# A change to a kernel

A Trainium2 kernel in raw Bass. Each change is traced through the code before it is run; then its result is given, and at the end why.

## The inputs

From the reference program:

~~~python
kernel_name = 'mk_vit_tower_cls_d1_tok_img1024_r4_459782'
~~~

The reference program's inputs, by name, type and shape:

~~~text
x: float32 [16, 96, 96, 3]
cls_tok: float32 [1, 1, 256]
L0_tok_W_proj: float32 [256, 768]
L0_tok_b_proj: float32 [256]
L0_tok_pos_emb: float32 [36, 256]
L0_attn_W_qkv: float32 [256, 768]
L0_attn_b_qkv: float32 [768]
L0_attn_W_out: float32 [256, 256]
L0_attn_b_out: float32 [256]
L0_ffn_w_red: float32 [256, 16]
L0_ffn_wg: float32 [8, 16]
L0_ffn_w1: float32 [8, 256, 1024]
L0_ffn_b1: float32 [8, 1024]
L0_ffn_w2: float32 [8, 1024, 256]
L0_ffn_b2: float32 [8, 256]
~~~

## The kernel

This version passes the check below. Parts that the changes do not touch are left out, as marked.

~~~python
from contextlib import ExitStack
import numpy as np
import concourse.bass as bass
from concourse import mybir
ALU = mybir.AluOpType
ACT = mybir.ActivationFunctionType
F32 = mybir.dt.float32
BF16 = mybir.dt.bfloat16
U32 = mybir.dt.uint32
I32 = mybir.dt.int32
AX = mybir.AxisListType
B, PATCHES, D, HEADS, DH = 16, 36, 256, 16, 16
S = PATCHES + 1
T = B * S
P = 128
NT = -(-T // P)
TP = NT * P
TAIL = T - (NT - 1) * P
PD = 768
KE = PD // P
KD = D // P
HH = HEADS // KD
HS = HH * S
PAIRS = B // 2
UNITS = PAIRS * KD
ROW_B = 64
ROWS = ROW_B + S
GH = 3
CH = -(-HH // GH)
GS = GH * S
VW = DH + 1
VI = HEADS * VW
E, F = 8, 1024
FT = F // P
SLOTS = E * P
OVF = (T + E * (P - 1)) // P - E
RING = 4
EPS = 1e-5
FAR = 4096.0
NOROW = 1024
_F = {}
# ... lines 42 to 47 left out
NF = _at
_B = {}
# ... lines 50 to 53 left out
NB = _at
PROJ_AT = {2 * (-(-min(P * (j + 1), T) // (2 * S)) - 1) + 1 + 4: j for j in range(NT)}
STEPS = max(PROJ_AT) + 4
def constants():
    cf = np.zeros((P, NF), np.float32)
    p = np.arange(P)
    def put(name, v):
        a, b = _F[name]
        cf[:, a:b] = v
# ... lines 63 to 76 left out
    def putb(name, v):
        a, b = _B[name]
        cb[:, a:b] = v
    putb("ident", np.eye(P)[:, :ROW_B])
    causal = np.where(np.arange(S)[None] <= p[:, None], 0.0, -1e30)
    putb("causal", np.tile(causal, (1, HH)))
    putb("ones", 1.0)
    putb("before", p[:, None] < p[None])
    putb("token", np.stack([tok // 8, tok % 8, np.ones_like(tok)], -1).reshape(P, -1))
    sel = np.zeros((S + 1, TP), np.float32)
    t = np.arange(T)
    sel[t % S, t] = 1.0
    sel[S, t] = t % S > 0
    return cf, cb.astype(np.dtype("bfloat16")), sel
def vit_tower(nc, embed_in, table, w_qkv, b_qk, b_v, w_out, b_out, wg, w_red_t, w1, b1, w2, b2,
              cf_d, cb_d, sel_d, out):
    ctx = ExitStack()
    with ctx:
        def sb(name, shape, dt=F32):
            return ctx.enter_context(nc.sbuf_tensor(name, shape, dt))
        def sem(name):
            return ctx.enter_context(nc.semaphore(name))
        hz_d = nc.dram_tensor("hz_scratch", [TP, 2 * D], F32, kind="Internal").ap()
        cf = sb("cf", [P, NF])
        cb = sb("cb", [P, NB], BF16)
        def C(name):
            a, b = _F[name]
            return cf[:, a:b]
        def CB(name):
            a, b = _B[name]
            return cb[:, a:b]
        ident = C("ident")
        sel = sb("sel", [S + 1, TP])
        tab = sb("tab", [S + 1, D])
        wqkv = sb("wqkv", [P, KD, 3 * D])
        wout = sb("wout", [P, KD, D])
        bqk = sb("bqk", [P, 2 * KD])
# ... lines 114 to 126 left out
        G = sb("G", [P, KD, E])
        early = sb("early", [P, KE * (TP + D)])
        emb = early[:, :].rearrange("p (k n) -> p k n", k=KE)
        vbd = early[0:GS, 0:B * VI + VW]
        h = sb("h", [P, NT, D])
        xnt = sb("xnt", [P, KD, TP])
# ... lines 133 to 152 left out
        hz = sb("hz", [P, NT, 2 * D])
        xn = hz[:, :, D:2 * D]
# ... lines 155 to 174 left out
        NTILE = E + OVF
# ... lines 176 to 194 left out
        def late(n):
            at[0] += n
            return early[:, at[0] - n:at[0]]
        rows = late(RING * 2 * D).rearrange("p (r n) -> p r n", r=RING)
        gt = late(2 * FT * P).rearrange("p (b f n) -> p b f n", b=2, f=FT)
        xt = late(2 * KD * P).rearrange("p (b k n) -> p b k n", b=2, k=KD)
        yout = late(2 * D).rearrange("p (b n) -> p b n", b=2)
        ysum = sb("ysum", [P, 2, D])
        w1s = sb("w1s", [P, RING, KD, F])
        w2s = sb("w2s", [P, RING, FT, D])
        thrice = [w[:, RING - 1, :, :].rearrange("p a b -> p (a b)")[:, 0:B * GS] for w in (w1s, w2s)]
        ps = ctx.enter_context(nc.psum_tensor("ps", [P, 8, 512], F32))
        BS, BP, BO, BV, BZ = 0, 2, 4, 6, 7
        cum = ps[:, 5, 64:64 + NT * E].rearrange("p (j e) -> p j e", e=E)
        cntp = ps[:, 5, 112:112 + E]
        lgp = [ps[:, bank, 320:320 + NT * E].rearrange("p (j e) -> p j e", e=E) for bank in (BZ, BV)]
        EARLY = 2
        infp = ps[:, 4, 128:128 + 6 * (E + OVF)].rearrange("p (t c) -> p t c", c=6)
        names = """loaded_sel loaded_tab loaded_cf loaded_cb loaded_wqkv loaded_wout loaded_bqk
            loaded_bv loaded_bout loaded_b1 loaded_b2 loaded_wg loaded_wred
            embedded h_saved veps_ready rstd_ready xn_ready xnt_ps xnt_ready thrice_ready
            wg_sq wg_norm wgn_ready wgnt_ps wgnt_ready g_ps g_ready bqs_ready
            qk_ps k_ready q_ready kbd_dve kbd_act v_zeroed v_ps v_ready pads_ready
            scores_ps shifted_ready probs_ready probst_ps probst_ready o_ps o_ready ot_ps ot_ready
            hb_ready proj_ps veps2_ready rstd2_ready h2_ready z_ready zt_ps zt_ready logits_ps
            hz_stored hot_ready low_ready elow_ready cum_ps info_ready place_ready info_ps slots_ready
            xt_ps xt_ready hidden_ps gelu_ready y_ps y_ready
            meta_ready oplace_ready oinfo_ps oslots_ready
            dve_chain""".split()
        q = {n: sem(n) for n in names}
        loaded_emb = [sem(f"loaded_emb{k}") for k in range(KE)]
        loaded_w = [sem(f"loaded_w{r}") for r in range(RING)]
        scattered = [sem(f"scattered{b}") for b in range(2)]
        gathered = [sem(f"gathered{r}") for r in range(RING)]
        block = ctx.enter_context(nc.Block())
        def used_columns(ap):
            return ap.rearrange("p (a s) -> p a s", a=2)[:, :, 0:S]
        def tile_of(t):
            b1t = b1s[:, t, :] if t < E else b1o[:, t - E, :]
            b2t = b2s[:, t, :] if t < E else b2o[:, t - E, :]
            return t % RING, b1t, b2t
        @block.sync
        def _(sp):
            for k in range(KE):
                sp.dma_start(emb[:, k, :], embed_in[k]).then_inc(loaded_emb[k], 16)
            sp.dma_start(wqkv[:, :, :], w_qkv.rearrange("(k p) n -> p k n", p=P)).then_inc(q["loaded_wqkv"], 16)
            sp.dma_start(wout[:, :, :], w_out.rearrange("(k p) n -> p k n", p=P)).then_inc(q["loaded_wout"], 16)
            def load_expert(t):
                r = t % RING
                if t >= RING:
                    sp.wait_ge(q["y_ps"], t - RING + 1)
                sp.dma_start(w1s[:, r, :, :], w1[t].rearrange("(k p) f -> p k f", p=P)).then_inc(loaded_w[r], 16)
                sp.dma_start(w2s[:, r, :, :], w2[t].rearrange("(k p) d -> p k d", p=P)).then_inc(loaded_w[r], 16)
            for t in range(RING - 1):
                load_expert(t)
            for j in range(NT):
                if j == 2:
                    sp.wait_ge(q["v_ps"], PAIRS)
                    load_expert(RING - 1)
                sp.wait_ge(q["z_ready"], j + 1)
                sp.dma_start(hz_d[j * P:(j + 1) * P, :], hz[:, j, :]).then_inc(q["hz_stored"], 16)
            for t in range(RING, E):
                load_expert(t)
            sp.wait_ge(q["meta_ready"], 1)
            n = sp.value_load(meta[0:1, OVF:OVF + 1], min_val=0, max_val=OVF)
            for i in range(OVF):
                with sp.If(n > i):
                    e = sp.value_load(meta[0:1, i:i + 1], min_val=0, max_val=E - 1)
                    r = (E + i) % RING
                    sp.wait_ge(q["y_ps"], E + i - RING + 1)
                    sp.dma_start(w1s[:, r, :, :],
                                 w1[bass.ds(e, 1)].rearrange("o (k p) f -> p (o k) f", p=P)).then_inc(loaded_w[r], 16)
                    sp.dma_start(w2s[:, r, :, :],
                                 w2[bass.ds(e, 1)].rearrange("o (k p) d -> p (o k) d", p=P)).then_inc(loaded_w[r], 16)
                    sp.dma_start(b1o[:, i, :],
                                 b1[bass.ds(e, 1)].rearrange("o p f -> p (o f)")).then_inc(loaded_w[r], 16)
                    sp.dma_start(b2o[:, i, :], b2[bass.ds(e, 1)].partition_broadcast(P).rearrange("p o d -> p (o d)"))\
                      .then_inc(loaded_w[r], 16)
            for b in range(2):
                sp.wait_ge(scattered[b], 16 * E // 2)
        @block.scalar
        def _(act):
# ... lines 277 to 281 left out
            act.dma_start(cb[:, :], cb_d).then_inc(q["loaded_cb"], 16)
            act.dma_start(bqk[:, :], b_qk).then_inc(q["loaded_bqk"], 16)
            act.dma_start(bv[:, :], b_v).then_inc(q["loaded_bv"], 16)
            act.dma_start(bout[:, :], b_out.partition_broadcast(P)).then_inc(q["loaded_bout"], 16)
            act.dma_start(b1s[:, :, :], b1.rearrange("e p f -> p e f")).then_inc(q["loaded_b1"], 16)
            act.dma_start(b2s[:, :, :], b2.partition_broadcast(P)).then_inc(q["loaded_b2"], 16)
            for j in range(NT):
                act.wait_ge(q["embedded"], j + 1)
                nc.scalar.activation(h[:, j, :], ps[:, j, 0:D], ACT.Copy).then_inc(q["h_saved"], 1)
            for j in range(NT):
                act.wait_ge(q["xnt_ps"], j + 1)
                nc.scalar.activation(xnt[:, :, j * P:(j + 1) * P],
                                     ps[:, 5 + 2 * (j % 2), 0:KD * P].rearrange("p (k n) -> p k n", k=KD),
                                     ACT.Copy).then_inc(q["xnt_ready"], 1)
            act.wait_ge(q["xnt_ready"], NT)
            for k in range(KD):
                nc.scalar.activation(thrice[k].rearrange("p (b r s) -> p b r s", r=GH, s=S),
                                     xnt[:, k, 0:T].rearrange("p (b s) -> p b s", s=S).unsqueeze(2)
                                     .to_broadcast([P, B, GH, S]), ACT.Copy).then_inc(q["thrice_ready"], 1)
            act.wait_ge(q["bqs_ready"], 1)
            act.wait_ge(q["pads_ready"], 1)
            for c in range(KD):
                act.wait_ge(q["qk_ps"], KD + c + 1)
                nc.scalar.activation(qt[:, c, 0:T].rearrange("p (a n) -> p a n", a=2),
                                     ps[:, 2 + 2 * c:4 + 2 * c, 0:T // 2],
                                     ACT.Identity, bias=bqs[:, c:c + 1], scale=DH ** -0.5).then_inc(q["q_ready"], 1)
            act.wait_ge(q["k_ready"], 2)
            act.wait_ge(q["loaded_cf"], 16)
            for hd in range(5, HH):
                nc.scalar.activation(kbd[:, 1, :, hd, :], kt[:, 1, :].rearrange("p (b s) -> p b s", s=S), ACT.Copy,
                                     scale=C("kmask")[:, hd:hd + 1]).then_inc(q["kbd_act"], 1)
            act.wait_ge(q["loaded_bv"], 16)
            zj = 0
            for i in range(STEPS):
# ... lines 316 to 320 left out
                if 0 <= i - 1 < UNITS:
                    u = i - 1
                    act.wait_ge(q["probst_ps"], u + 1)
                    if u >= 2:
                        act.wait_ge(q["o_ps"], u - 1)
                    nc.scalar.activation(probst[:, u % 2, :], ps[0:GS, BP + u % 2, 0:CH * ROWS], ACT.Copy)\
                        .then_inc(q["probst_ready"], 1)
                if 0 <= i - 3 < UNITS:
                    u = i - 3
                    pair, c = u // 2, u % 2
                    act.wait_ge(q["ot_ps"], u + 1)
                    src = used_columns(ps[:, BO + u % 2, 320:320 + 2 * ROW_B])
                    nc.scalar.activation(ot[:, c, pair * 2 * S:(pair + 1) * 2 * S].rearrange("p (a s) -> p a s", a=2),
                                         src, ACT.Identity, bias=bv[:, c:c + 1]).then_inc(q["ot_ready"], 1)
                if i - 2 in PROJ_AT:
# ... lines 336 to 339 left out
                    nc.scalar.activation(zt[:, j % 2, :, :],
                                         ps[:, BZ, 0:KD * P].rearrange("p (k n) -> p k n", k=KD),
                                         ACT.Copy).then_inc(q["zt_ready"], 1)
            act.wait_ge(q["low_ready"], 1)
            nc.scalar.activation(elow[:, :, :], low[:, :, :], ACT.Exp).then_inc(q["elow_ready"], 1)
            act.wait_ge(q["loaded_b1"], 16)
            def gelu(t):
                b1t = tile_of(t)[1]
                if t >= 2:
                    act.wait_ge(q["y_ps"], t - 1)
                for f in range(FT):
                    if f % 4 == 0:
                        act.wait_ge(q["hidden_ps"], 2 * t + f // 4 + 1)
                    nc.scalar.activation(gt[:, t % 2, f, :],
                                         ps[:, 2 * (t % 2) + f // 4, (f % 4) * P:(f % 4 + 1) * P],
                                         ACT.Gelu, bias=b1t[:, f:f + 1]).then_inc(q["gelu_ready"], 1)
# ... lines 356 to 359 left out
            for i in range(OVF):
                with act.If(n > i):
                    act.wait_ge(loaded_w[i % RING], 32 * 2 + 64)
                    gelu(E + i)
        @block.tensor
        def _(pe):
            pe.wait_ge(q["wgn_ready"], 1)
            nc.tensor.transpose(ps[0:16, BZ, 0:E], wgn[:, :], ident[0:E, 0:E]).then_inc(q["wgnt_ps"], 1)
            pe.wait_ge(q["wgnt_ready"], 1)
            pe.wait_ge(q["loaded_wred"], 16)
# ... lines 370 to 376 left out
            for j in range(NT):
                nc.tensor.matmul(ps[:, j, 0:D], sel[:, j * P:(j + 1) * P], tab[:, :], start=True, stop=False)
            def embed(k, j):
                return nc.tensor.matmul(ps[:, j, 0:D], emb[:, k, j * P:(j + 1) * P], emb[:, k, TP:TP + D],
                                        start=False, stop=(k == KE - 1))
            for k in range(KE - 3):
# ... lines 383 to 387 left out
            for j in range(NT):
                for k in range(KE - 3, KE):
                    m = embed(k, j)
                m.then_inc(q["embedded"], 1)
            def turn_normalised(j):
                pe.wait_ge(q["xn_ready"], j + 1)
                if j >= 2:
                    pe.wait_ge(q["xnt_ready"], j - 1)
                for k in range(KD):
                    m = nc.tensor.transpose(ps[:, 5 + 2 * (j % 2), k * P:(k + 1) * P], xn[:, j, k * P:(k + 1) * P], ident)
                m.then_inc(q["xnt_ps"], 1)
            HALF = T // 2
            for j in range(-(-HALF // P)):
                turn_normalised(j)
            pe.wait_ge(q["loaded_wqkv"], 16)
            pe.wait_ge(q["h_saved"], NT)
            pe.wait_ge(q["g_ready"], 1)
            pe.wait_ge(q["xnt_ready"], -(-HALF // P))
            for a in range(2):
                for n, (col, bank) in enumerate(((D, 0), (D + P, 6), (0, 2), (P, 4))):
                    for k in range(KD):
                        m = nc.tensor.matmul(ps[:, bank + a, 0:HALF], wqkv[:, k, col:col + P],
                                             xnt[:, k, a * HALF:(a + 1) * HALF], start=(k == 0), stop=(k == KD - 1))
                    if a:
                        m.then_inc(q["qk_ps"], 1)
                if a == 0:
                    for j in range(-(-HALF // P), NT):
                        turn_normalised(j)
                    pe.wait_ge(q["xnt_ready"], NT)
            def values(pair):
                if pair >= 1:
                    pe.wait_ge(q["v_ready"], pair)
                else:
                    pe.wait_ge(q["k_ready"], 2)
                    pe.wait_ge(q["thrice_ready"], KD)
                for a in range(2):
                    t0 = (2 * pair + a) * GS
                    for k in range(KD):
                        lhs = thrice[k][:, t0:t0 + GS]
                        m = nc.tensor.matmul(ps[0:GS, BV, a * D:(a + 1) * D], lhs, wqkv[:, k, 2 * D:3 * D],
                                             start=(k == 0), stop=(k == KD - 1))
                m.then_inc(q["v_ps"], 1)
            def scores(u):
                pair, c = u // 2, u % 2
                bank = BS + u % 2
                if u < 2:
                    pe.wait_ge(q["q_ready"], u + 1)
                    pe.wait_ge(q["kbd_dve"], (HH, HH + 5)[u])
                    if u:
                        pe.wait_ge(q["kbd_act"], HH - 5)
                else:
                    pe.wait_ge(q["shifted_ready"], u - 1)
                for a, w in ((0, ROW_B), (1, S)):
                    t0 = (2 * pair + a) * S
                    nc.tensor.matmul(ps[a * ROW_B:a * ROW_B + w, bank, 0:HS], qt[:, c, t0:t0 + w],
                                     kbd[:, c, 2 * pair + a, :, :].rearrange("p h s -> p (h s)"), start=True, stop=False)
                for a, w in ((0, ROW_B), (1, S)):
                    m = nc.tensor.matmul(ps[a * ROW_B:a * ROW_B + w, bank, 0:HS], CB("ident")[0:S, 0:w],
                                         CB("causal")[0:S, :], start=False, stop=True)
                m.then_inc(q["scores_ps"], 1)
            def transposed(u):
                pe.wait_ge(q["probs_ready"], u + 1)
                if u >= 2:
                    pe.wait_ge(q["probst_ready"], u - 1)
                for g in range(CH):
                    m = nc.tensor.transpose(ps[0:GS, BP + u % 2, g * ROWS:(g + 1) * ROWS],
                                            probs[:, u % 2, g * GS:(g + 1) * GS], ident[0:ROWS, 0:ROWS])
                m.then_inc(q["probst_ps"], 1)
            def attend(u):
                pair, c = u // 2, u % 2
                pe.wait_ge(q["probst_ready"], u + 1)
                pe.wait_ge(q["v_ready"], pair + 1)
                if u >= 2:
                    pe.wait_ge(q["ot_ready"], u - 1)
                for g in range(CH):
                    col = 2 * pair * VI + (c * HH + g * GH) * VW
                    rhs = early[0:GS, col:col + 2 * VI].rearrange("p (a n) -> p a n", a=2)[:, :, 0:GH * VW]
                    dst = ps[0:ROWS, BO + u % 2, 0:2 * CH * GH * VW].rearrange("p (a n) -> p a n", a=2)
                    m = nc.tensor.matmul(dst[:, :, g * GH * VW:(g + 1) * GH * VW],
                                         probst[:, u % 2, g * ROWS:(g + 1) * ROWS], rhs, start=True, stop=True)
                m.then_inc(q["o_ps"], 1)
            def turned(u):
                pe.wait_ge(q["o_ready"], u + 1)
                nc.tensor.transpose(ps[:, BO + u % 2, 320:320 + ROWS], o[:, u % 2, :], ident[0:ROWS, 0:ROWS])\
                    .then_inc(q["ot_ps"], 1)
            pe.wait_ge(q["loaded_cb"], 16)
            pe.wait_ge(q["pads_ready"], 1)
            values(0)
            for i in range(STEPS):
                if i < UNITS:
                    scores(i)
                    if i % 2 == 0 and i // 2 + 1 < PAIRS:
                        values(i // 2 + 1)
                if 0 <= i - 1 < UNITS:
                    transposed(i - 1)
                if 0 <= i - 2 < UNITS:
                    attend(i - 2)
                if 0 <= i - 3 < UNITS:
                    turned(i - 3)
                if i - 3 in PROJ_AT:
                    j = PROJ_AT[i - 3]
                    pe.wait_ge(q["zt_ready"], j + 1)
                    if j == EARLY:
                        pe.wait_ge(q["v_ready"], PAIRS)
                    for k in range(KD):
                        m = nc.tensor.matmul(lgp[j >= EARLY][:, j, :], zt[:, j % 2, k, :], G[:, k, :],
                                             start=(k == 0), stop=(k == KD - 1))
                    m.then_inc(q["logits_ps"], 1)
                if i - 2 in PROJ_AT:
                    j = PROJ_AT[i - 2]
                    pe.wait_ge(q["z_ready"], j + 1)
                    for k in range(KD):
                        m = nc.tensor.transpose(ps[:, BZ, k * P:(k + 1) * P],
                                                hz[:, j, D + k * P:D + (k + 1) * P], ident)
                    m.then_inc(q["zt_ps"], 1)
                if i in PROJ_AT:
                    j = PROJ_AT[i]
                    if j == 0:
                        pe.wait_ge(q["loaded_wout"], 16)
                    else:
                        pe.wait_ge(q["zt_ready"], j)
                    pe.wait_ge(q["ot_ready"], i - 3)
                    for k in range(KD):
                        m = nc.tensor.matmul(ps[:, BZ, 0:D], ot[:, k, j * P:(j + 1) * P], wout[:, k, :],
                                             start=(k == 0), stop=(k == KD - 1))
                    m.then_inc(q["proj_ps"], 1)
            pe.wait_ge(q["hot_ready"], 1)
            hot_flat = hotb[:, :, :].rearrange("p j e -> p (j e)")
            nc.tensor.matmul(cum.rearrange("p j e -> p (j e)"), CB("before"), hot_flat, start=True, stop=False)
            for i in range(NT - 1):
                m = nc.tensor.matmul(cum[:, i + 1:NT, :], CB("ones"),
# ... lines 519 to 523 left out
            def slot_info(t, c):
                for j in range(NT):
                    m = nc.tensor.matmul(infp[:, t, :], place[:, j, c:c + P], info[:, j, :],
                                         start=(j == 0), stop=(j == NT - 1))
                return m
# ... lines 529 to 534 left out
            def turn_rows(t):
                pe.wait_ge(gathered[t % RING], 16 * (t // RING + 1))
                if t >= 2:
                    pe.wait_ge(q["xt_ready"], t - 1)
                for k in range(KD):
                    m = nc.tensor.transpose(ps[:, 6 + t % 2, k * P:(k + 1) * P],
                                            rows[:, t % RING, D + k * P:D + (k + 1) * P], ident)
                m.then_inc(q["xt_ps"], 1)
            def hidden(t):
                r = t % RING
                pe.wait_ge(loaded_w[r], 32 * (t // RING + 1) + (32 if t >= E else 0))
                pe.wait_ge(q["xt_ready"], t + 1)
                if t >= 2:
# ... lines 548 to 555 left out
            def down(t):
                r = t % RING
                if t >= 2:
                    pe.wait_ge(q["y_ready"], t - 1)
                for f in range(FT):
                    pe.wait_ge(q["gelu_ready"], FT * t + f + 1)
                    m = nc.tensor.matmul(ps[:, 4 + t % 2, 0:D], gt[:, t % 2, f, :], w2s[:, r, f, :],
                                         start=(f == 0), stop=(f == FT - 1))
                m.then_inc(q["y_ps"], 1)
# ... lines 565 to 587 left out
        def _(dve):
            chain = [0]
            def link(ins):
                chain[0] += 1
                ins.then_inc(q["dve_chain"], 1)
                dve.wait_ge(q["dve_chain"], chain[0])
            V = nc.vector
# ... lines 595 to 599 left out
            link(V.reciprocal(wgv[:, 3:4], wgv[:, 2:3]))
            V.tensor_scalar(wgn[:, :], wgs[:, :], wgv[:, 3:4], None, ALU.mult).then_inc(q["wgn_ready"], 1)
            dve.wait_ge(q["loaded_bqk"], 16)
            V.tensor_scalar(bqs[:, :], bqk[:, 0:KD], DH ** -0.5, None, ALU.mult).then_inc(q["bqs_ready"], 1)
            def norm_stats(src, st, m, ve, j, signal):
                link(V.bn_stats(st[:, j, :], src))
                link(V.bn_aggr(m[:, j, :], st[:, j, :]))
                V.tensor_scalar(ve[:, j:j + 1], m[:, j, 1:2], EPS, None, ALU.add).then_inc(signal, 1)
            def norm_apply(dst, src, m, rs, j):
                return V.tensor_scalar(dst, src, m[:, j, 0:1], rs[:, j:j + 1], ALU.subtract, ALU.mult)
            dve.wait_ge(q["wgnt_ps"], 1)
            V.tensor_copy(wgnt[:, :], ps[0:16, BZ, 0:E]).then_inc(q["wgnt_ready"], 1)
            dve.wait_ge(q["g_ps"], 1)
            V.tensor_copy(G[:, :, :], ps[:, BZ, 16:16 + KD * E].rearrange("p (k e) -> p k e", e=E))\
                .then_inc(q["g_ready"], 1)
            for j in range(NT + 1):
                if j < NT:
                    dve.wait_ge(q["h_saved"], j + 1)
                    norm_stats(h[:, j, :], stats, mv, veps, j, q["veps_ready"])
                if j:
                    dve.wait_ge(q["rstd_ready"], j)
                    norm_apply(xn[:, j - 1, :], h[:, j - 1, :], mv, rstd, j - 1).then_inc(q["xn_ready"], 1)
            for c in range(KD):
                dve.wait_ge(q["qk_ps"], c + 1)
                V.tensor_scalar(kt[:, c, :].rearrange("p (a n) -> p a n", a=2), ps[:, 6 * c:6 * c + 2, 0:T // 2],
                                bqk[:, KD + c:KD + c + 1], None, ALU.add).then_inc(q["k_ready"], 1)
                dve.wait_ge(q["k_ready"], c + 1)
                for hd in range(HH if c == 0 else 5):
                    V.tensor_scalar(kbd[:, c, :, hd, :], kt[:, c, :].rearrange("p (b s) -> p b s", s=S),
                                    C("kmask")[:, hd:hd + 1], None, ALU.mult).then_inc(q["kbd_dve"], 1)
            def values(pair):
                if pair == 0:
                    dve.wait_ge(q["v_zeroed"], 2)
                dve.wait_ge(q["v_ps"], pair + 1)
                V.tensor_tensor(
                    vbd[:, 2 * pair * VI:2 * (pair + 1) * VI].rearrange("p (h w) -> p h w", w=VW)[:, :, 0:DH],
                    ps[0:GS, BV, :].rearrange("p (h w) -> p h w", w=DH),
                    C("vmask")[0:GS, :].unsqueeze(2).to_broadcast([GS, 2 * HEADS, DH]), ALU.mult).then_inc(q["v_ready"], 1)
            values(0)
            for i in range(STEPS):
                if i < UNITS:
                    s3 = ps[0:ROWS, BS + i % 2, 0:HS].rearrange("p (h s) -> p h s", s=S)
                    dve.wait_ge(q["scores_ps"], i + 1)
                    link(V.tensor_reduce(negmax[:, i % 2, :], s3, AX.X, ALU.max, negate=True))
                    if i >= 2:
                        dve.wait_ge(q["probs_ready"], i - 1)
                    V.tensor_tensor(shifted[:, i % 2, :].rearrange("p (h s) -> p h s", s=S), s3,
                                    negmax[:, i % 2, :].unsqueeze(2).to_broadcast([ROWS, HH, S]), ALU.add)\
                        .then_inc(q["shifted_ready"], 1)
                    if i % 2 == 0 and i // 2 + 1 < PAIRS:
                        values(i // 2 + 1)
                if 0 <= i - 2 < UNITS:
                    u = i - 2
                    o4 = ps[0:ROWS, BO + u % 2, 0:2 * CH * GH * VW].rearrange("p (a h w) -> p a h w", a=2, w=VW)
                    dve.wait_ge(q["o_ps"], u + 1)
                    link(V.reciprocal(rsum[:, u % 2, :], o4[:, 0, 0:HH, DH:VW].rearrange("p h w -> p (h w)")))
                    if u >= 2:
                        dve.wait_ge(q["ot_ps"], u - 1)
                    for a, (r0, r1) in enumerate(((0, ROW_B), (ROW_B, ROWS))):
                        m = V.tensor_tensor(o[r0:r1, u % 2, :].rearrange("p (h w) -> p h w", w=DH),
                                            o4[r0:r1, a, 0:HH, 0:DH],
                                            rsum[r0:r1, u % 2, :].unsqueeze(2).to_broadcast([r1 - r0, HH, DH]), ALU.mult)
                        if a == 0:
                            link(m)
                    m.then_inc(q["o_ready"], 1)
                if i in PROJ_AT:
                    j = PROJ_AT[i]
                    dve.wait_ge(q["proj_ps"], j + 1)
                    dve.wait_ge(q["hb_ready"], j + 1)
                    V.tensor_tensor(hz[:, j, 0:D], ps[:, BZ, 0:D], h[:, j, :], ALU.add).then_inc(q["h2_ready"], 1)
                    dve.wait_ge(q["h2_ready"], j + 1)
                    norm_stats(hz[:, j, 0:D], stats2, mv2, veps2, j, q["veps2_ready"])
                if i - 1 in PROJ_AT:
                    j = PROJ_AT[i - 1]
                    dve.wait_ge(q["rstd2_ready"], j + 1)
                    norm_apply(hz[:, j, D:2 * D], hz[:, j, 0:D], mv2, rstd2, j).then_inc(q["z_ready"], 1)
            over_e = lambda ap: ap.unsqueeze(2).to_broadcast([P, NT, E])
            over_j = lambda ap: ap.unsqueeze(1).to_broadcast([P, NT, E])
# ... lines 678 to 684 left out
            link(V.tensor_tensor(cand[:, :, :], over_j(C("revidx")), over_e(best[:, :]), ALU.is_equal))
            V.tensor_tensor(hotb[:, :, :], cand[:, :, :], over_e(C("valid")), ALU.mult).then_inc(q["hot_ready"], 1)
            V.tensor_tensor(hot[:, :, :], cand[:, :, :], over_e(C("valid")), ALU.mult)
            link(V.tensor_tensor(low[:, :, :], lg[:, :, :], over_e(lmax[:, :]), ALU.subtract))
# ... lines 689 to 697 left out
            def places(c0, c1):
                for j in range(NT):
                    m = V.tensor_scalar(place[:, j, c0:c1], C("iota")[:, c0:c1], key[:, j:j + 1], None, ALU.is_equal)
                m.then_inc(q["place_ready"], 1)
# ... lines 702 to 710 left out
            V.tensor_copy(info[:, :, 5], rem[:, 1, :]).then_inc(q["info_ready"], 1)
            def slots(t0, t1, signal):
                link(V.tensor_copy(inf[:, t0:t1, :], infp[:, t0:t1, :]))
                V.scalar_tensor_tensor(rowf[:, t0:t1], inf[:, t0:t1, 0], 8.0, inf[:, t0:t1, 1], ALU.mult, ALU.add)
                V.tensor_scalar(skip[:, t0:t1], inf[:, t0:t1, 2], -float(NOROW), float(NOROW), ALU.mult, ALU.add)
                link(V.tensor_tensor(sc2[:, t0:t1], inf[:, t0:t1, 3], inf[:, t0:t1, 4], ALU.add))
                V.tensor_tensor(slotscore[:, t0:t1], sc2[:, t0:t1], inf[:, t0:t1, 5], ALU.add)
                link(V.tensor_tensor(srowu[:, t0:t1], rowf[:, t0:t1], skip[:, t0:t1], ALU.add))
                V.tensor_copy(growu[:, t0:t1], rowf[:, t0:t1]).then_inc(signal, 1)
            dve.wait_ge(q["info_ps"], 1)
            slots(0, 2, q["slots_ready"])
# ... lines 722 to 743 left out
            def rows_turned(t):
                dve.wait_ge(q["xt_ps"], t + 1)
                if t >= 2:
                    dve.wait_ge(q["hidden_ps"], 2 * (t - 1))
                V.tensor_copy(xt[:, t % 2, :, :],
                              ps[:, 6 + t % 2, 0:D].rearrange("p (k n) -> p k n", k=KD))\
                    .then_inc(q["xt_ready"], 1)
            def result(t):
                b2t = tile_of(t)[2]
                dve.wait_ge(q["y_ps"], t + 1)
                c = V.tensor_tensor(ysum[:, t % 2, :], ps[:, 4 + t % 2, 0:D], b2t, ALU.add)
                link(c)
                if t >= 2:
                    dve.wait_ge(scattered[t % 2], 16 * (t // 2))
                V.scalar_tensor_tensor(yout[:, t % 2, :], ysum[:, t % 2, :], slotscore[:, t:t + 1],
                                       rows[:, t % RING, 0:D], ALU.mult, ALU.add).then_inc(q["y_ready"], 1)
            dve.wait_ge(q["loaded_b2"], 16)
            rows_turned(0)
# ... lines 762 to 782 left out
        def _(pool):
            pool.memset(qt[:, :, T:TP], 0.0)
            pool.memset(ot[:, :, T:TP], 0.0)
            pool.memset(probs[:, :, HS:(HH + 1) * S], 0.0).then_inc(q["pads_ready"], 1)
            pool.wait_ge(q["loaded_cf"], 16)
            pool.wait_ge(q["wg_sq"], 1)
            pool.tensor_tensor(wgv[:, 1:2], wgv[:, 0:1], C("pow")[0:E, 1:2], ALU.pow).then_inc(q["wg_norm"], 1)
            for j in range(NT):
                pool.wait_ge(q["veps_ready"], j + 1)
                pool.tensor_tensor(rstd[:, j:j + 1], veps[:, j:j + 1], C("pow")[:, 0:1], ALU.pow)\
                    .then_inc(q["rstd_ready"], 1)
            pool.memset(vbd, 0.0).then_inc(q["v_zeroed"], 1)
            pool.wait_ge(q["v_zeroed"], 1)
            pool.tensor_copy(
                vbd[:, 0:B * VI].rearrange("p (a h w) -> p a h w", a=B // 2, w=VW)[:, :, :, DH],
                C("vmask")[0:GS, :].unsqueeze(1).to_broadcast([GS, B // 2, 2 * HEADS])).then_inc(q["v_zeroed"], 1)
            pool.wait_ge(q["loaded_bout"], 16)
            for j in range(NT):
                pool.wait_ge(q["xn_ready"], j + 1)
                pool.tensor_tensor(h[:, j, :], h[:, j, :], bout[:, :], ALU.add).then_inc(q["hb_ready"], 1)
            for j in range(NT):
                pool.wait_ge(q["veps2_ready"], j + 1)
                pool.tensor_tensor(rstd2[:, j:j + 1], veps2[:, j:j + 1], C("pow")[:, 0:1], ALU.pow)\
                    .then_inc(q["rstd2_ready"], 1)
            def gather(t):
                pool.indirect_dma_start(rows[:, t % RING, :], None, hz_d,
                                        bass.IndirectOffsetOnAxis(growu[:, t:t + 1], 0)).then_inc(gathered[t % RING], 16)
            def scatter(t):
                pool.wait_ge(q["y_ready"], t + 1)
                pool.indirect_dma_start(out, bass.IndirectOffsetOnAxis(srowu[:, t:t + 1], 0), yout[:, t % 2, :], None,
                                        bounds_check=T - 1, oob_is_err=False).then_inc(scattered[t % 2], 16)
            pool.wait_ge(q["hz_stored"], 16 * NT)
            for t in range(RING):
                pool.wait_ge(q["slots_ready"], 1 if t < 2 else 2)
                gather(t)
            for t in range(E):
                scatter(t)
                if t + RING < E:
                    gather(t + RING)
            pool.wait_ge(q["meta_ready"], 1)
            n = pool.value_load(meta[0:1, OVF:OVF + 1], min_val=0, max_val=OVF)
            with pool.If(n > 0):
                pool.wait_ge(q["oslots_ready"], 1)
                pool.nop()
            for i in range(OVF):
                with pool.If(n > i):
                    gather(E + i)
                    scatter(E + i)
                    pool.wait_ge(scattered[i % 2], 16 * ((E + i) // 2 + 1))
_OUT = ((B, S, D), "float32")
def kernel(**inputs):
# ... lines 834 to 863 left out
    args = [nc.dram_tensor(n, v.shape, mybir.dt.from_np(v.dtype), kind="ExternalInput").ap() for n, v in arrays.items()]
    out = nc.dram_tensor("out", [T, D], F32, kind="ExternalOutput").ap()
# ... lines 866 to 869 left out
~~~

## The check

Each version is built for the chip and then run in the instruction-level simulator with its race detector on. The run must end, and the outputs must be finite and agree with the reference within bounds. A version can fail by a data race, a semaphore race, a deadlock, NaN or inf, wrong values, a read of memory that it has not written, or a refusal by the build. The simulator fills memory that was never written with NaN and refuses most reads of bytes that still belong to an earlier tile.

## Change 1, to the kernel above

~~~diff
--- before.py
+++ after.py
@@ -97,6 +97,7 @@
         def sem(name):
             return ctx.enter_context(nc.semaphore(name))
         hz_d = nc.dram_tensor("hz_scratch", [TP, 2 * D], F32, kind="Internal").ap()
+        v_d = nc.dram_tensor("v_scratch", [TP, D], F32, kind="Internal").ap()
         cf = sb("cf", [P, NF])
         cb = sb("cb", [P, NB], BF16)
         def C(name):
@@ -202,7 +203,9 @@
         ysum = sb("ysum", [P, 2, D])
         w1s = sb("w1s", [P, RING, KD, F])
         w2s = sb("w2s", [P, RING, FT, D])
-        thrice = [w[:, RING - 1, :, :].rearrange("p a b -> p (a b)")[:, 0:B * GS] for w in (w1s, w2s)]
+        vrow = hz[:, :, 0:D]
+        v3 = [w[0:GS, RING - 1, :, :].rearrange("p a b -> p (a b)").rearrange("p (b d) -> p b d", d=D)
+              for w in (w1s, w2s)]
         ps = ctx.enter_context(nc.psum_tensor("ps", [P, 8, 512], F32))
         BS, BP, BO, BV, BZ = 0, 2, 4, 6, 7
         cum = ps[:, 5, 64:64 + NT * E].rearrange("p (j e) -> p j e", e=E)
@@ -212,9 +215,9 @@
         infp = ps[:, 4, 128:128 + 6 * (E + OVF)].rearrange("p (t c) -> p t c", c=6)
         names = """loaded_sel loaded_tab loaded_cf loaded_cb loaded_wqkv loaded_wout loaded_bqk
             loaded_bv loaded_bout loaded_b1 loaded_b2 loaded_wg loaded_wred
-            embedded h_saved veps_ready rstd_ready xn_ready xnt_ps xnt_ready thrice_ready
+            embedded h_saved veps_ready rstd_ready xn_ready xnt_ps xnt_ready vrow_ps vrow_ready vrow_stored
             wg_sq wg_norm wgn_ready wgnt_ps wgnt_ready g_ps g_ready bqs_ready
-            qk_ps k_ready q_ready kbd_dve kbd_act v_zeroed v_ps v_ready pads_ready
+            qk_ps k_ready q_ready kbd_dve kbd_act v_zeroed v_ready pads_ready
             scores_ps shifted_ready probs_ready probst_ps probst_ready o_ps o_ready ot_ps ot_ready
             hb_ready proj_ps veps2_ready rstd2_ready h2_ready z_ready zt_ps zt_ready logits_ps
             hz_stored hot_ready low_ready elow_ready cum_ps info_ready place_ready info_ps slots_ready
@@ -223,12 +226,17 @@
             dve_chain""".split()
         q = {n: sem(n) for n in names}
         loaded_emb = [sem(f"loaded_emb{k}") for k in range(KE)]
+        loaded_v = [sem(f"loaded_v{g}") for g in range(2)]
         loaded_w = [sem(f"loaded_w{r}") for r in range(RING)]
         scattered = [sem(f"scattered{b}") for b in range(2)]
         gathered = [sem(f"gathered{r}") for r in range(RING)]
+        HALF_T = -(-(T // 2) // P)
         block = ctx.enter_context(nc.Block())
         def used_columns(ap):
             return ap.rearrange("p (a s) -> p a s", a=2)[:, :, 0:S]
+        def vrow_at(j):
+            at_ = j - HALF_T if j >= HALF_T else j
+            return ps[:, 7 - at_ // 2, (at_ % 2) * D:(at_ % 2 + 1) * D]
         def tile_of(t):
             b1t = b1s[:, t, :] if t < E else b1o[:, t - E, :]
             b2t = b2s[:, t, :] if t < E else b2o[:, t - E, :]
@@ -245,11 +253,21 @@
                     sp.wait_ge(q["y_ps"], t - RING + 1)
                 sp.dma_start(w1s[:, r, :, :], w1[t].rearrange("(k p) f -> p k f", p=P)).then_inc(loaded_w[r], 16)
                 sp.dma_start(w2s[:, r, :, :], w2[t].rearrange("(k p) d -> p k d", p=P)).then_inc(loaded_w[r], 16)
-            for t in range(RING - 1):
-                load_expert(t)
+            load_expert(0)
+            load_expert(1)
+            for g, (j0, j1) in enumerate(((0, HALF_T), (HALF_T, NT))):
+                sp.wait_ge(q["vrow_ready"], j1)
+                sp.dma_start(v_d[j0 * P:j1 * P, :].rearrange("(j p) d -> p j d", p=P), vrow[:, j0:j1, :])\
+                  .then_inc(q["vrow_stored"], 16)
+                sp.wait_ge(q["vrow_stored"], 16 * (g + 1))
+                b0, b1_ = g * B // 2, (g + 1) * B // 2
+                for r in range(GH):
+                    sp.dma_start(v3[g][r * S:(r + 1) * S, :, :],
+                                 v_d[b0 * S:b1_ * S, :].rearrange("(b s) d -> s b d", s=S)).then_inc(loaded_v[g], 16)
+            load_expert(2)
             for j in range(NT):
                 if j == 2:
-                    sp.wait_ge(q["v_ps"], PAIRS)
+                    sp.wait_ge(q["v_ready"], PAIRS)
                     load_expert(RING - 1)
                 sp.wait_ge(q["z_ready"], j + 1)
                 sp.dma_start(hz_d[j * P:(j + 1) * P, :], hz[:, j, :]).then_inc(q["hz_stored"], 16)
@@ -288,20 +306,19 @@
             for j in range(NT):
                 act.wait_ge(q["embedded"], j + 1)
                 nc.scalar.activation(h[:, j, :], ps[:, j, 0:D], ACT.Copy).then_inc(q["h_saved"], 1)
-            for j in range(NT):
-                act.wait_ge(q["xnt_ps"], j + 1)
-                nc.scalar.activation(xnt[:, :, j * P:(j + 1) * P],
-                                     ps[:, 5 + 2 * (j % 2), 0:KD * P].rearrange("p (k n) -> p k n", k=KD),
-                                     ACT.Copy).then_inc(q["xnt_ready"], 1)
-            act.wait_ge(q["xnt_ready"], NT)
-            for k in range(KD):
-                nc.scalar.activation(thrice[k].rearrange("p (b r s) -> p b r s", r=GH, s=S),
-                                     xnt[:, k, 0:T].rearrange("p (b s) -> p b s", s=S).unsqueeze(2)
-                                     .to_broadcast([P, B, GH, S]), ACT.Copy).then_inc(q["thrice_ready"], 1)
+            for j0, j1 in ((0, HALF_T), (HALF_T, NT)):
+                for j in range(j0, j1):
+                    act.wait_ge(q["xnt_ps"], j + 1)
+                    nc.scalar.activation(xnt[:, :, j * P:(j + 1) * P],
+                                         ps[:, 5, (j % 2) * D:(j % 2 + 1) * D].rearrange("p (k n) -> p k n", k=KD),
+                                         ACT.Copy).then_inc(q["xnt_ready"], 1)
+                for j in range(j0, j1):
+                    act.wait_ge(q["vrow_ps"], j + 1)
+                    nc.scalar.activation(vrow[:, j, :], vrow_at(j), ACT.Copy).then_inc(q["vrow_ready"], 1)
             act.wait_ge(q["bqs_ready"], 1)
             act.wait_ge(q["pads_ready"], 1)
             for c in range(KD):
-                act.wait_ge(q["qk_ps"], KD + c + 1)
+                act.wait_ge(q["qk_ps"], 2 * c + 2)
                 nc.scalar.activation(qt[:, c, 0:T].rearrange("p (a n) -> p a n", a=2),
                                      ps[:, 2 + 2 * c:4 + 2 * c, 0:T // 2],
                                      ACT.Identity, bias=bqs[:, c:c + 1], scale=DH ** -0.5).then_inc(q["q_ready"], 1)
@@ -394,44 +411,44 @@
                 if j >= 2:
                     pe.wait_ge(q["xnt_ready"], j - 1)
                 for k in range(KD):
-                    m = nc.tensor.transpose(ps[:, 5 + 2 * (j % 2), k * P:(k + 1) * P], xn[:, j, k * P:(k + 1) * P], ident)
+                    m = nc.tensor.transpose(ps[:, 5, (j % 2) * D + k * P:(j % 2) * D + (k + 1) * P],
+                                            xn[:, j, k * P:(k + 1) * P], ident)
                 m.then_inc(q["xnt_ps"], 1)
+            def value_rows(j):
+                pe.wait_ge(q["xnt_ready"], j + 1)
+                if j >= HALF_T:
+                    pe.wait_ge(q["vrow_ready"], j - HALF_T + 1)
+                for k in range(KD):
+                    m = nc.tensor.matmul(vrow_at(j), xnt[:, k, j * P:(j + 1) * P], wqkv[:, k, 2 * D:3 * D],
+                                         start=(k == 0), stop=(k == KD - 1))
+                m.then_inc(q["vrow_ps"], 1)
             HALF = T // 2
-            for j in range(-(-HALF // P)):
+            for j in range(HALF_T):
                 turn_normalised(j)
             pe.wait_ge(q["loaded_wqkv"], 16)
+            for j in range(HALF_T):
+                value_rows(j)
             pe.wait_ge(q["h_saved"], NT)
             pe.wait_ge(q["g_ready"], 1)
-            pe.wait_ge(q["xnt_ready"], -(-HALF // P))
             for a in range(2):
-                for n, (col, bank) in enumerate(((D, 0), (D + P, 6), (0, 2), (P, 4))):
+                for n, (col, bank) in enumerate(((D, 0), (0, 2), (D + P, 6), (P, 4))):
+                    if n == 2:
+                        pe.wait_ge(q["vrow_ready"], NT if a else HALF_T)
                     for k in range(KD):
                         m = nc.tensor.matmul(ps[:, bank + a, 0:HALF], wqkv[:, k, col:col + P],
                                              xnt[:, k, a * HALF:(a + 1) * HALF], start=(k == 0), stop=(k == KD - 1))
                     if a:
                         m.then_inc(q["qk_ps"], 1)
                 if a == 0:
-                    for j in range(-(-HALF // P), NT):
+                    for j in range(HALF_T, NT):
                         turn_normalised(j)
-                    pe.wait_ge(q["xnt_ready"], NT)
-            def values(pair):
-                if pair >= 1:
-                    pe.wait_ge(q["v_ready"], pair)
-                else:
-                    pe.wait_ge(q["k_ready"], 2)
-                    pe.wait_ge(q["thrice_ready"], KD)
-                for a in range(2):
-                    t0 = (2 * pair + a) * GS
-                    for k in range(KD):
-                        lhs = thrice[k][:, t0:t0 + GS]
-                        m = nc.tensor.matmul(ps[0:GS, BV, a * D:(a + 1) * D], lhs, wqkv[:, k, 2 * D:3 * D],
-                                             start=(k == 0), stop=(k == KD - 1))
-                m.then_inc(q["v_ps"], 1)
+                    for j in range(HALF_T, NT):
+                        value_rows(j)
             def scores(u):
                 pair, c = u // 2, u % 2
                 bank = BS + u % 2
                 if u < 2:
-                    pe.wait_ge(q["q_ready"], u + 1)
+                    pe.wait_ge(q["q_ready"], KD)
                     pe.wait_ge(q["kbd_dve"], (HH, HH + 5)[u])
                     if u:
                         pe.wait_ge(q["kbd_act"], HH - 5)
@@ -472,12 +489,9 @@
                     .then_inc(q["ot_ps"], 1)
             pe.wait_ge(q["loaded_cb"], 16)
             pe.wait_ge(q["pads_ready"], 1)
-            values(0)
             for i in range(STEPS):
                 if i < UNITS:
                     scores(i)
-                    if i % 2 == 0 and i // 2 + 1 < PAIRS:
-                        values(i // 2 + 1)
                 if 0 <= i - 1 < UNITS:
                     transposed(i - 1)
                 if 0 <= i - 2 < UNITS:
@@ -487,8 +501,6 @@
                 if i - 3 in PROJ_AT:
                     j = PROJ_AT[i - 3]
                     pe.wait_ge(q["zt_ready"], j + 1)
-                    if j == EARLY:
-                        pe.wait_ge(q["v_ready"], PAIRS)
                     for k in range(KD):
                         m = nc.tensor.matmul(lgp[j >= EARLY][:, j, :], zt[:, j % 2, k, :], G[:, k, :],
                                              start=(k == 0), stop=(k == KD - 1))
@@ -620,22 +632,13 @@
                     dve.wait_ge(q["rstd_ready"], j)
                     norm_apply(xn[:, j - 1, :], h[:, j - 1, :], mv, rstd, j - 1).then_inc(q["xn_ready"], 1)
             for c in range(KD):
-                dve.wait_ge(q["qk_ps"], c + 1)
+                dve.wait_ge(q["qk_ps"], 2 * c + 1)
                 V.tensor_scalar(kt[:, c, :].rearrange("p (a n) -> p a n", a=2), ps[:, 6 * c:6 * c + 2, 0:T // 2],
                                 bqk[:, KD + c:KD + c + 1], None, ALU.add).then_inc(q["k_ready"], 1)
                 dve.wait_ge(q["k_ready"], c + 1)
                 for hd in range(HH if c == 0 else 5):
                     V.tensor_scalar(kbd[:, c, :, hd, :], kt[:, c, :].rearrange("p (b s) -> p b s", s=S),
                                     C("kmask")[:, hd:hd + 1], None, ALU.mult).then_inc(q["kbd_dve"], 1)
-            def values(pair):
-                if pair == 0:
-                    dve.wait_ge(q["v_zeroed"], 2)
-                dve.wait_ge(q["v_ps"], pair + 1)
-                V.tensor_tensor(
-                    vbd[:, 2 * pair * VI:2 * (pair + 1) * VI].rearrange("p (h w) -> p h w", w=VW)[:, :, 0:DH],
-                    ps[0:GS, BV, :].rearrange("p (h w) -> p h w", w=DH),
-                    C("vmask")[0:GS, :].unsqueeze(2).to_broadcast([GS, 2 * HEADS, DH]), ALU.mult).then_inc(q["v_ready"], 1)
-            values(0)
             for i in range(STEPS):
                 if i < UNITS:
                     s3 = ps[0:ROWS, BS + i % 2, 0:HS].rearrange("p (h s) -> p h s", s=S)
@@ -646,8 +649,6 @@
                     V.tensor_tensor(shifted[:, i % 2, :].rearrange("p (h s) -> p h s", s=S), s3,
                                     negmax[:, i % 2, :].unsqueeze(2).to_broadcast([ROWS, HH, S]), ALU.add)\
                         .then_inc(q["shifted_ready"], 1)
-                    if i % 2 == 0 and i // 2 + 1 < PAIRS:
-                        values(i // 2 + 1)
                 if 0 <= i - 2 < UNITS:
                     u = i - 2
                     o4 = ps[0:ROWS, BO + u % 2, 0:2 * CH * GH * VW].rearrange("p (a h w) -> p a h w", a=2, w=VW)
@@ -796,6 +797,13 @@
             pool.tensor_copy(
                 vbd[:, 0:B * VI].rearrange("p (a h w) -> p a h w", a=B // 2, w=VW)[:, :, :, DH],
                 C("vmask")[0:GS, :].unsqueeze(1).to_broadcast([GS, B // 2, 2 * HEADS])).then_inc(q["v_zeroed"], 1)
+            pool.wait_ge(q["v_zeroed"], 2)
+            for pair in range(PAIRS):
+                pool.wait_ge(loaded_v[pair // (PAIRS // 2)], 16 * GH)
+                pool.tensor_tensor(
+                    vbd[:, 2 * pair * VI:2 * (pair + 1) * VI].rearrange("p (h w) -> p h w", w=VW)[:, :, 0:DH],
+                    v3[pair // (PAIRS // 2)][:, 2 * (pair % (PAIRS // 2)):2 * (pair % (PAIRS // 2)) + 2, :].rearrange("p a (h w) -> p (a h) w", w=DH),
+                    C("vmask")[0:GS, :].unsqueeze(2).to_broadcast([GS, 2 * HEADS, DH]), ALU.mult).then_inc(q["v_ready"], 1)
             pool.wait_ge(q["loaded_bout"], 16)
             for j in range(NT):
                 pool.wait_ge(q["xn_ready"], j + 1)
~~~

### Trace

1. The hunks in order, with B=16, S=37, T=592, NT=5, TP=640, GS=111, HALF_T=ceil(296/128)=3, PAIRS=8.
- DRAM `v_d` [640,256] is new.
- `thrice` goes. `vrow` = `hz[:, :, 0:D]`. `v3[g]` is ring slot 3 of `w1s`/`w2s`, partitions 0..110.
- Semaphores: out `thrice_ready`, `v_ps`; in `vrow_ps`, `vrow_ready`, `vrow_stored`, two `loaded_v`. `vrow_at` places value rows in PSUM banks 7 and 6.
- SP: experts 0 and 1, two store and reload groups, expert 2; slot 3 now waits on `v_ready`.
- ACT: `xnt` read from halves of bank 5, then `vrow` copies; new `qk_ps` thresholds.
- PE: transposes go to halves of bank 5, `value_rows` is new, QK order changes, `values` and its waits go.
- DVE: `values` goes, threshold `2*c+1`. Pool: the masked value product.

2. Shapes and addresses. A ring slot of `w1s` holds 2*1024=2048 floats per partition and one of `w2s` holds 8*256=2048. Both split into 8 batches of 256, so `v3[g]` is [111,8,256]. Group 0 stores rows 0..383 and reloads tokens 0..295. Group 1 stores rows 384..639 and reloads 296..591, where 296..383 come from group 0. Each destination is partitions 37r..37r+36 by DMA. This is the same (r, s) layout that `thrice` produced. Row 640 is the limit of both `v_d` and `hz`, so nothing runs out of bounds.

3. DRAM ordering. Can a reload precede its store? `sp.wait_ge(q["vrow_stored"], 16 * (g + 1))` asks for 16, then 32, and the second store is issued only after the first 16. No two stores fill one count together. Group 1 writes rows from 384 while group 0 reads below 296, so they are disjoint. `loaded_v[g]` collects three DMAs and is waited at 48, the full total.

4. Lifetime of `vrow` in `hz`. DVE writes `hz[:, j, 0:D]` at projection j. `PROJ_AT` steps are 7, 11, 15, 17, 19 for j=0..4. j=0 needs `ot_ready` 4, so `v_ready` 2, so `loaded_v[0]`, so the first store is complete. j=3 needs `ot_ready` 14, so `v_ready` 7, so `loaded_v[1]`, so the second store is complete. `xn` lies in columns D..2D, clear of `vrow`. The lifetime closes.

5. Slot 3. Expert 3 overwrites `v3`, and SP waits `q["v_ready"], PAIRS` first. All eight Pool products have then finished reading. Does anything load slot 3 earlier? The early calls are t=0, 1, 2, so no.

6. Pool. The operands are all in SBUF: `vbd` [111,32,16], the `v3` slice flattened to 32 groups of 16, and the broadcast `vmask`. GpSimd may read all of them. `pool.wait_ge(q["v_zeroed"], 2)` orders the memset and the ones column before the products. Pairs 0..3 use `loaded_v[0]` and pairs 4..7 use `loaded_v[1]`. The `hb_ready` loop now comes after these. DVE needs `hb_ready` only at step 7, and `loaded_v[1]` depends on the norms, PE and ACT, none of which needs `hb_ready`. No cycle arises.

7. Deadlock among PE, ACT and SP. PE: turns 0, 1, 2, value rows 0, 1, 2, QK for a=0, turns 3, 4, value rows 3, 4, QK for a=1. ACT: xnt 0..2, vrow 0..2, xnt 3, 4, vrow 3, 4. Turn 2 needs xnt 0 and turn 3 needs xnt 1. Value rows 3 needs `vrow_ready` 1. QK n=2 for a=0 needs 3, which ACT has supplied. For a=1 it needs 5, which the preceding value rows allow. `loaded_wqkv` is issued before SP's new waits. It runs through.

8. QK thresholds. The increments for a=1 come in the order K0, Q0, K1, Q1. DVE waits 1 and 3, ACT waits 2 and 4: correct. The removed `xnt_ready` waits are covered by `value_rows(2)` waiting 3 and `value_rows(4)` waiting 5. Bank 6 (K1, a=0) follows `vrow_ready` 3. Banks 7 and 5 (a=1) follow `vrow_ready` 5. `scores` now waits `q_ready` KD, and `kbd_dve` 8 covers the K0 reads of banks 0 and 1. Banks 6 and 7 are next used by projection and logits, behind step 7.

9. Bank 7 and G. `value_rows(0)` writes bank 7 before PE's second `g_ready` wait, the one ahead of QK. It needs xnt 0, which needs `xn_ready` 1, which DVE raises after its G copy. VectorE is strict FIFO by the Trainium skill's TensorE page, and a drain separates the ops, so the path leads back to the copy.

10. Banks shared between PE and ACT. The old transposes alternated between banks 5 and 7. Now tile j uses `ps[:, 5, (j % 2) * D ...]`. Turn 0 writes bank 5 columns 0..255 and ACT reads them after `xnt_ps` 1. Turn 1 writes columns 256..511 of bank 5, waiting only for `xn_ready` 2, because `if j >= 2` exempts it. Turn 2 waits `xnt_ready` 1, while ACT may be reading tile 1 in the same bank. Does any semaphore separate the PE write of tile j+1 from the ACT read of tile j? None does for tiles 0/1, 1/2 and 3/4: the guard works two tiles back and protects bytes only.

11. The same question for value rows. `vrow_at(0)` is bank 7 columns 0..255, `vrow_at(1)` is bank 7 columns 256..511, `vrow_at(2)` is bank 6. `value_rows(1)` waits `xnt_ready` 2 and nothing about `vrow_ready`. ACT reads row 0 from bank 7 after `vrow_ps` 1. If `loaded_wqkv` arrives late, PE issues rows 0 and 1 back to back, and ACT's read of row 0 starts as PE writes row 1. Rows 3 and 4 repeat it: row 4 waits for `vrow_ready` 2, already met, and not for row 3's read.

12. Do disjoint columns excuse it? The Trainium skill's PSUM page says TensorE writing and ScalarE reading one bank and quadrant at once raises PSUM_COLLISION, even with disjoint columns, and wants guarding by bank × quadrant. All 128 partitions are used, so every quadrant is shared. The base kernel respects this: `lgp` moves logits from j=2 on to bank 6. In bank 7 their columns 320 and up would meet DVE's read of projection 3 at columns 0..255 around steps 17 and 18.

13. Values if the collision is ignored. `start=True` on row 1 clears only written-bits, and row 0's group is already complete. Its data survives, so the arithmetic is right. The has_written rule gives no separate fault.

14. Weighing. Addresses, counts, DRAM ordering, lifetimes and progress all close. The open place is the unordered PE write beside the ACT read in bank 5 for turns 0/1, 1/2 and 3/4, and in bank 7 for value rows 0/1 and 3/4. The bank 5 pair is met first if the detector goes by order. The bank 7 pair is the likelier overlap in time. The forecast is a PSUM bank conflict, with some doubt over whether the accesses coincide or are checked by bank.

Verdict before the run: it fails with a data race (chance of passing: 30 in 100).

### Result

The version failed with a data race.

~~~text
PsumBankConflict: PSUM bank conflict (core 0): Activation READ(ps) and the earlier PE WRITE(ps) both use PSUM bank 5, partitions 0-31, and nothing orders them: the earlier instruction is PE instruction #42 and engine Activation is only synchronized with PE instructions through #40.
Prior Instruction I-646 :  PE Matmult out=[dt.float32@ps_set+2944:[[4096, 128], [1, 128]]] in=[dt.float32@cf_set:[[1284, 128], [1, 128]], dt.float32@hz_set+896:[[2560, 128], [1, 128]]] start_tensor_calc=True stop_tensor_calc=True is_transpose=True tile_size=(128, 128) tile_position=(0, 0)  update:S[xnt_ps]++1
Current Instruction I-259 : ACT Activation wait:S[xnt_ps]>=1 out=[dt.float32@xnt_set:[[1280, 128], [640, 2], [1, 128]]] in=[dt.float32@ps_set+2560:[[4096, 128], [1, 256]], 0, 1, 0] func=ActivationFunctionType.Copy  update:S[xnt_ready]++1
~~~

## Trying a fix

Step 10 found it: I-646 (PE #42) is tile 1's second transpose at 2944, I-259 tile 0's read at 2560, both bank 5, synchronized only through #40. Step 11's bank 7 needs mending too. Also `attend`, `c == 1`, `g == 2`, reads Pool's next-pair head 0 without waiting.

~~~diff
--- before.py
+++ after.py
@@ -409,6 +409,6 @@
             def turn_normalised(j):
                 pe.wait_ge(q["xn_ready"], j + 1)
-                if j >= 2:
-                    pe.wait_ge(q["xnt_ready"], j - 1)
+                if j >= 1:
+                    pe.wait_ge(q["xnt_ready"], j)
                 for k in range(KD):
                     m = nc.tensor.transpose(ps[:, 5, (j % 2) * D + k * P:(j % 2) * D + (k + 1) * P],
@@ -417,6 +417,6 @@
             def value_rows(j):
                 pe.wait_ge(q["xnt_ready"], j + 1)
-                if j >= HALF_T:
-                    pe.wait_ge(q["vrow_ready"], j - HALF_T + 1)
+                if j >= 1:
+                    pe.wait_ge(q["vrow_ready"], j)
                 for k in range(KD):
                     m = nc.tensor.matmul(vrow_at(j), xnt[:, k, j * P:(j + 1) * P], wqkv[:, k, 2 * D:3 * D],
@@ -474,5 +474,5 @@
                 pair, c = u // 2, u % 2
                 pe.wait_ge(q["probst_ready"], u + 1)
-                pe.wait_ge(q["v_ready"], pair + 1)
+                pe.wait_ge(q["v_ready"], min(pair + 1 + c, PAIRS))
                 if u >= 2:
                     pe.wait_ge(q["ot_ready"], u - 1)
~~~

Each turn and each value row now follows ACT's read of the previous one, so banks 5 and 7 are never shared in flight. ACT's order, xnt 0..2, vrow 0..2, xnt 3, 4, vrow 3, 4, supplies every count without a cycle. The `v_ready` wait covers the padded head's read into the next pair, and Pool's products need nothing from attention. What remains is risk in the DMA reloads, in lines left out, or from ordering that the removed `values` gave. Chance of passing: 80 in 100.

The patched version passed the check.

The pass confirms that waiting for the previous tile's read closes the conflict in bank 5. It does not single out the bank 7 or `attend` mend, and the patched version was not run on a chip. This is a cure, with order added: the overlap of a transpose or value row with ACT's copy of its predecessor goes. Row 2 waits for row 1's read though `vrow_at(2)` is alone in bank 6.

## Why change 1 failed

The rule is that engines must be kept apart by bank × quadrant, not by address, as the Trainium skill's PSUM page has it. Before the change the guard was the same, but `5 + 2 * (j % 2)` gave neighbouring tiles banks 5 and 7, so looking two tiles back was enough.

A chip can be harmed too: the same page measured a TensorE write overlapping a ScalarE read as an error with wrong data, even at disjoint columns. No run shows whether these two overlap in time on a chip.

The trace in hindsight. Step 10 decided it. The result settles step 14's doubt: the check goes by bank and by order. The bank 7 pairs of step 11 never showed in a message of their own; the patched version orders them.

Step 14 is false where it says that the counts all close: the count that `attend` awaits on `v_ready` is one short at c=1 for every pair but the last, though this leaves the read unordered only in pairs 0 to 2. With `GH` 3 and `HH` 8, `attend` at c=1, g=2 reads heads 14, 15 and 16. For a=1, head 16 is head 0 of the next pair, which in pairs 0 to 2 Pool may be writing, since only `v_ready` pair+1 is awaited there. Formerly DVE wrote it before a `shifted_ready` that PE awaited. No run reported that race; it follows from the printed lines. Step 14's "likelier overlap in time" for bank 7 was a guess.

To carry over. When a change packs successive PE outputs into two halves of one PSUM bank, check that each PE write is ordered, before or after, against the other engine's read of the neighbouring half wherever the two share a quadrant, since a two-back guard protects only the bytes. When a producer moves to another engine, recheck reads that run past their own block.
